# Softmax reciprocals: two-step DRAM store and broadcast in place of direct broadcast stores from SBUF

A Trainium2 kernel in raw Bass, reviewed for correctness before it was run.

## The reference

~~~python
import numpy as np
import jax
import jax.numpy as jnp
def _softmax(x, axis=-1):
    return jax.nn.softmax(x, axis=axis)
def _gelu(x):
    return jax.nn.gelu(x, approximate=True)
def _silu(x):
    return jax.nn.silu(x)
def _sigmoid(x):
    return jax.nn.sigmoid(x)
def _layernorm(x, axis=-1, eps=1e-05):
    m = jnp.mean(x, axis=axis, keepdims=True)
    v = jnp.var(x, axis=axis, keepdims=True)
    return (x - m) / jnp.sqrt(v + eps)
def _scatter_add(tgt, idx, src, axis=0):
    return tgt.at[idx].add(src)
def _segment_sum(src, seg, n):
    return jax.ops.segment_sum(src, seg, n)
kernel_name = 'mk_cond_seq_d2_seqx_r4_04f29e'
def setup_inputs(seed: int=0):
    np.random.seed(seed)
    _w = jnp.asarray
    def _rec_inputs():
        import jax
        import jax.numpy as jnp
        _rk = jax.random.key(seed)
        x = -0.0002928 + 1 * jax.random.normal(jax.random.fold_in(_rk, 1), (8, 512, 256), jnp.float32)
        _lenS = 512 - jax.random.randint(jax.random.fold_in(_rk, 7), (8,), 0, max(1, 512 // 4) + 1, jnp.int32)
        _lenS2 = 512 - jax.random.randint(jax.random.fold_in(_rk, 8), (8,), 0, max(1, 512 // 4) + 1, jnp.int32)
        itok_B_0_7 = jax.random.randint(jax.random.fold_in(_rk, 11), (8,), 0, 8, jnp.int32)
        itok_B_34_63 = jax.random.randint(jax.random.fold_in(_rk, 13), (8,), 34, 64, jnp.int32)
        fside_Bx16xSxS_0 = -1.47943e-05 + 1.00017 * jax.random.normal(jax.random.fold_in(_rk, 14), (8, 16, 512, 512), jnp.float32)
        _validS = jnp.arange(512)[None, :] < _lenS[:, None]
        _validS2 = jnp.arange(512)[None, :] < _lenS2[:, None]
        _causal = jnp.tril(jnp.ones((512, 512), dtype=bool))
        mask_Bx1xSxS_bk0 = jnp.logical_not(jnp.broadcast_to(_validS[:, None, None, :], (8, 1, 512, 512)))
        return (x, itok_B_0_7, itok_B_34_63, fside_Bx16xSxS_0, mask_Bx1xSxS_bk0)
    x, itok_B_0_7, itok_B_34_63, fside_Bx16xSxS_0, mask_Bx1xSxS_bk0 = _rec_inputs()
    def _L0_cond_setup():
        import jax, jax.numpy as jnp
        import numpy as np
        E, H, I = (8, 256, 1024)
        B, S = (4, 256)
        LN_EPS = 1e-12
        key = jax.random.key(seed)
        ks = jax.random.split(key, 8)
        x = jax.random.normal(ks[0], (B, S, H), dtype=jnp.float32)
        expert_idx = jax.random.randint(ks[1], (B,), 0, E, dtype=jnp.int64)
        Wi = jax.random.normal(ks[2], (E, H, I), dtype=jnp.float32) * 0.02
        bi = jnp.zeros((E, I), dtype=jnp.float32)
        Wo = jax.random.normal(ks[3], (E, I, H), dtype=jnp.float32) * 0.02
        bo = jnp.zeros((E, H), dtype=jnp.float32)
        gamma = jnp.ones((E, H), dtype=jnp.float32)
        beta = jnp.zeros((E, H), dtype=jnp.float32)
        return {'input_tensor': x, 'expert_idx': expert_idx, 'Wi': Wi, 'bi': bi, 'Wo': Wo, 'bo': bo, 'gamma': gamma, 'beta': beta}
    _L0_cond_all = _L0_cond_setup()
    _L0_cond_in = {k: v for k, v in _L0_cond_all.items() if k in ('Wi', 'bi', 'Wo', 'bo', 'gamma', 'beta')}
    del _L0_cond_all
    def _L1_cond_setup():
        import jax, jax.numpy as jnp
        import numpy as np
        import math
        D_MODEL = 256
        N_HEAD = 16
        HEAD_DIM = D_MODEL // N_HEAD
        D_FF = 1024
        NUM_STEPS = 100.0
        RESCALE = 4000.0
        EPS = 1e-05
        def _sin_emb(t):
            half = D_MODEL // 2
            x = t.astype(jnp.float32) / NUM_STEPS * RESCALE
            freqs = jnp.exp(jnp.arange(half, dtype=jnp.float32) * (-math.log(10000.0) / (half - 1)))
            e = x[:, None] * freqs[None, :]
            return jnp.concatenate([jnp.sin(e), jnp.cos(e)], axis=-1)
        def _ln(x):
            m = jnp.mean(x, axis=-1, keepdims=True)
            v = jnp.var(x, axis=-1, keepdims=True)
            return (x - m) / jnp.sqrt(v + EPS)
        def _gelu2(x):
            return x * jax.nn.sigmoid(1.702 * x)
        key = jax.random.key(seed)
        ks = jax.random.split(key, 24)
        B, S, D, F = (4, 128, D_MODEL, D_FF)
        std = 0.02
        inp = {'src': jax.random.normal(ks[0], (B, S, D), dtype=jnp.float32), 'src_mask': jax.random.randint(ks[1], (B, 1, S, S), 0, 2).astype(bool), 'timestep': jax.random.randint(ks[2], (B,), 0, 100, dtype=jnp.int32), 'attention_bias': jax.random.normal(ks[3], (B, N_HEAD, S, S), dtype=jnp.float32), 'W_ada': jax.random.normal(ks[4], (D, 2 * D), dtype=jnp.float32) * std, 'b_ada': jnp.zeros((2 * D,), dtype=jnp.float32), 'Wq': jax.random.normal(ks[5], (D, D), dtype=jnp.float32) * std, 'bq': jnp.zeros((D,), dtype=jnp.float32), 'Wk': jax.random.normal(ks[6], (D, D), dtype=jnp.float32) * std, 'bk': jnp.zeros((D,), dtype=jnp.float32), 'Wv': jax.random.normal(ks[7], (D, D), dtype=jnp.float32) * std, 'bv': jnp.zeros((D,), dtype=jnp.float32), 'Wo': jax.random.normal(ks[8], (D, D), dtype=jnp.float32) * std, 'bo': jnp.zeros((D,), dtype=jnp.float32), 'W1': jax.random.normal(ks[9], (D, F), dtype=jnp.float32) * std, 'b1': jnp.zeros((F,), dtype=jnp.float32), 'W2': jax.random.normal(ks[10], (F, D), dtype=jnp.float32) * std, 'b2': jnp.zeros((D,), dtype=jnp.float32), 'g2': jnp.ones((D,), dtype=jnp.float32), 'beta2': jnp.zeros((D,), dtype=jnp.float32)}
        return inp
    _L1_cond_all = _L1_cond_setup()
    _L1_cond_in = {k: v for k, v in _L1_cond_all.items() if k in ('W_ada', 'b_ada', 'Wq', 'bq', 'Wk', 'bk', 'Wv', 'bv', 'Wo', 'bo', 'W1', 'b1', 'W2', 'b2', 'g2', 'beta2')}
    del _L1_cond_all
    return {'x': x, 'itok_B_0_7': itok_B_0_7, 'itok_B_34_63': itok_B_34_63, 'fside_Bx16xSxS_0': fside_Bx16xSxS_0, 'mask_Bx1xSxS_bk0': mask_Bx1xSxS_bk0, 'L0_cond_Wi': _L0_cond_in['Wi'], 'L0_cond_bi': _L0_cond_in['bi'], 'L0_cond_Wo': _L0_cond_in['Wo'], 'L0_cond_bo': _L0_cond_in['bo'], 'L0_cond_gamma': _L0_cond_in['gamma'], 'L0_cond_beta': _L0_cond_in['beta'], 'L1_cond_W_ada': _L1_cond_in['W_ada'], 'L1_cond_b_ada': _L1_cond_in['b_ada'], 'L1_cond_Wq': _L1_cond_in['Wq'], 'L1_cond_bq': _L1_cond_in['bq'], 'L1_cond_Wk': _L1_cond_in['Wk'], 'L1_cond_bk': _L1_cond_in['bk'], 'L1_cond_Wv': _L1_cond_in['Wv'], 'L1_cond_bv': _L1_cond_in['bv'], 'L1_cond_Wo': _L1_cond_in['Wo'], 'L1_cond_bo': _L1_cond_in['bo'], 'L1_cond_W1': _L1_cond_in['W1'], 'L1_cond_b1': _L1_cond_in['b1'], 'L1_cond_W2': _L1_cond_in['W2'], 'L1_cond_b2': _L1_cond_in['b2'], 'L1_cond_g2': _L1_cond_in['g2'], 'L1_cond_beta2': _L1_cond_in['beta2']}
def reference(x, itok_B_0_7, itok_B_34_63, fside_Bx16xSxS_0, mask_Bx1xSxS_bk0, L0_cond_Wi, L0_cond_bi, L0_cond_Wo, L0_cond_bo, L0_cond_gamma, L0_cond_beta, L1_cond_W_ada, L1_cond_b_ada, L1_cond_Wq, L1_cond_bq, L1_cond_Wk, L1_cond_bk, L1_cond_Wv, L1_cond_bv, L1_cond_Wo, L1_cond_bo, L1_cond_W1, L1_cond_b1, L1_cond_W2, L1_cond_b2, L1_cond_g2, L1_cond_beta2):
    import jax
    import jax.numpy as jnp
    def _L0_cond_ref(input_tensor, expert_idx, Wi, bi, Wo, bo, gamma, beta):
        import jax, jax.numpy as jnp
        import numpy as np
        E, H, I = (8, 256, 1024)
        B, S = (4, 256)
        LN_EPS = 1e-12
        Wi_b = Wi[expert_idx]
        bi_b = bi[expert_idx]
        Wo_b = Wo[expert_idx]
        bo_b = bo[expert_idx]
        g_b = gamma[expert_idx]
        be_b = beta[expert_idx]
        h = jax.nn.gelu(jnp.einsum('bsh,bhi->bsi', input_tensor, Wi_b) + bi_b[:, None, :], approximate=False)
        o = jnp.einsum('bsi,bih->bsh', h, Wo_b) + bo_b[:, None, :]
        r = o + input_tensor
        mu = jnp.mean(r, axis=-1, keepdims=True)
        var = jnp.mean(jnp.square(r - mu), axis=-1, keepdims=True)
        y = (r - mu) * jax.lax.rsqrt(var + LN_EPS)
        return y * g_b[:, None, :] + be_b[:, None, :]
    def _L1_cond_ref(src, src_mask, timestep, attention_bias, W_ada, b_ada, Wq, bq, Wk, bk, Wv, bv, Wo, bo, W1, b1, W2, b2, g2, beta2):
        import jax, jax.numpy as jnp
        import numpy as np
        import math
        D_MODEL = 256
        N_HEAD = 16
        HEAD_DIM = D_MODEL // N_HEAD
        D_FF = 1024
        NUM_STEPS = 100.0
        RESCALE = 4000.0
        EPS = 1e-05
        def _sin_emb(t):
            half = D_MODEL // 2
            x = t.astype(jnp.float32) / NUM_STEPS * RESCALE
            freqs = jnp.exp(jnp.arange(half, dtype=jnp.float32) * (-math.log(10000.0) / (half - 1)))
            e = x[:, None] * freqs[None, :]
            return jnp.concatenate([jnp.sin(e), jnp.cos(e)], axis=-1)
        def _ln(x):
            m = jnp.mean(x, axis=-1, keepdims=True)
            v = jnp.var(x, axis=-1, keepdims=True)
            return (x - m) / jnp.sqrt(v + EPS)
        def _gelu2(x):
            return x * jax.nn.sigmoid(1.702 * x)
        B, S, D = src.shape
        emb = jax.nn.silu(_sin_emb(timestep)) @ W_ada + b_ada
        scale, shift = jnp.split(emb[:, None, :], 2, axis=-1)
        x = _ln(src) * (1.0 + scale) + shift
        q = (x @ Wq + bq).reshape(B, S, N_HEAD, HEAD_DIM).transpose(0, 2, 1, 3)
        k = (x @ Wk + bk).reshape(B, S, N_HEAD, HEAD_DIM).transpose(0, 2, 1, 3)
        v = (x @ Wv + bv).reshape(B, S, N_HEAD, HEAD_DIM).transpose(0, 2, 1, 3)
        scores = jnp.einsum('bhqd,bhkd->bhqk', q / math.sqrt(HEAD_DIM), k)
        scores = scores + attention_bias
        scores = jnp.where(src_mask, -jnp.inf, scores.astype(jnp.float32))
        probs = jax.nn.softmax(scores, axis=-1).astype(v.dtype)
        ctx = jnp.einsum('bhqk,bhkd->bhqd', probs, v)
        ctx = ctx.transpose(0, 2, 1, 3).reshape(B, S, D)
        x = x + (ctx @ Wo + bo)
        h = _ln(x) * g2 + beta2
        ff = _gelu2(h @ W1 + b1) @ W2 + b2
        return x + ff
    x = _L0_cond_ref(x, itok_B_0_7, L0_cond_Wi, L0_cond_bi, L0_cond_Wo, L0_cond_bo, L0_cond_gamma, L0_cond_beta)
    x = _L1_cond_ref(x, mask_Bx1xSxS_bk0, itok_B_34_63, fside_Bx16xSxS_0, L1_cond_W_ada, L1_cond_b_ada, L1_cond_Wq, L1_cond_bq, L1_cond_Wk, L1_cond_bk, L1_cond_Wv, L1_cond_bv, L1_cond_Wo, L1_cond_bo, L1_cond_W1, L1_cond_b1, L1_cond_W2, L1_cond_b2, L1_cond_g2, L1_cond_beta2)
    return x
_drawn_inputs = setup_inputs
def setup_inputs(seed=0):
    import zlib
    import numpy as np
    out = dict(_drawn_inputs(seed))
    spreads = {'L0_cond_bi': (0.0, 0.1),
     'L0_cond_bo': (0.0, 0.1),
     'L0_cond_gamma': (1.0, 0.2),
     'L0_cond_beta': (0.0, 0.1),
     'L1_cond_b_ada': (0.0, 0.1),
     'L1_cond_bq': (0.0, 0.8),
     'L1_cond_bk': (0.0, 0.8),
     'L1_cond_bv': (0.0, 0.267),
     'L1_cond_bo': (0.0, 0.1),
     'L1_cond_b1': (0.0, 0.1),
     'L1_cond_b2': (0.0, 0.1),
     'L1_cond_g2': (1.0, 0.6),
     'L1_cond_beta2': (0.0, 0.676)}
    factors = {'fside_Bx16xSxS_0': 8.0, 'L1_cond_Wq': 8.0, 'L1_cond_Wk': 8.0}
    for name, (base, spread) in spreads.items():
        noise = np.random.default_rng([zlib.crc32(name.encode()), seed]).standard_normal(out[name].shape)
        drawn = base * np.exp(spread * noise) if base else spread * noise
        out[name] = jnp.asarray(drawn.astype(out[name].dtype))
    for name, factor in factors.items():
        out[name] = (out[name] * factor).astype(out[name].dtype)
    return out
~~~

## The kernel before

This version passed the check below.

Parts that the change does not touch are left out, as marked.

~~~python
from contextlib import ExitStack
import concourse.bass as bass
from concourse import mybir
F32 = mybir.dt.float32
F32R = mybir.dt.float32r
BF16 = mybir.dt.bfloat16
I32 = mybir.dt.int32
U8 = mybir.dt.uint8
ALU = mybir.AluOpType
ACT = mybir.ActivationFunctionType
AX = mybir.AxisListType
B, S, D, I, H, HD = 8, 512, 256, 1024, 16, 16
NT = S // 128
NK = D // 128
NM = I // 128
VW = HD + 1
PT = 16 * 6
NEG = -1.0e30
BIG = 3.0e38
TERMS = [(0, 0), (0, 1), (0, 2), (1, 0), (1, 1), (1, 2), (2, 0), (2, 1)]
NP3 = len(TERMS)
KR = HD * NP3
UNITS = B * H
N = UNITS * NT
NB, NP, NS, EARLY, MORE = 5, 8, 3, 5, 21
NH = 4
LAG, XLAG, PSTEP, CLAG, SLAG, FIRST = 4, 1, 4, 2, 12, 20
ON_ACT = (0, 2, 4)
ALONE, BY_PE = 25, 6
FIRST_TILES = 3
EARLY_C = 486
QK_STEP, ROWS_AT = 6, (184, 248, 312, 376, 440)
NR = 32
MIX = [1, 1, 1, 1, 1, 2, 2, 1, 1, 1, 1, 1, 1, 1, 0]
SIDE_A, SIDE_END, SIDE_C = (1, 3), (0, 1, 1, 1, 2, 2, 2, 2), (1, 2, 3)
PI = 3.1415925
class Port:
    def __init__(self, e):
        self.e, self.passed = e, {}
    def wait_ge(self, sem, n):
        if n > self.passed.get(sem.name, 0):
            self.e.wait_ge(sem, n)
            self.passed[sem.name] = n
def rows(a):
    return a.rearrange("(t p) d -> p t d", p=128)
def kpn(a):
    return a.rearrange("(k p) n -> p k n", p=128)
def bc(a, n):
    return a.unsqueeze(1).broadcast_to([128, n, D])
def advance(steps, n):
    for _ in range(n):
        if next(steps, "end") == "end":
            return
def drain(steps):
    for _ in steps:
        pass
def turned_bank(n):
    return n % 3 if n < MORE else (n - MORE - 1) % 4
def turned_depth(n):
    return 3 if n < MORE else 4
def evac_on_act(n):
    return n < ALONE or n % 5 in ON_ACT
def evacs(n):
    full, rest = divmod(max(n + 1 - ALONE, 0), 5)
    a = min(n + 1, ALONE) + full * len(ON_ACT) + sum(i < rest for i in ON_ACT)
    return a, n + 1 - a
def on_pool(u):
    return u >= BY_PE and u % 4 != 3
def masks(u, half):
    return 2 * sum(on_pool(i) for i in range(u)) + half + 1
def program(nc, x, x_t, itok, tstep, bias, mask, Wi, bi, Wo0, bo0, gam, bet, Wada, bada, Wq, bq, Wk, bk, Wv, bv,
            Wo, bo, W1, b1, W2, b2, g2, be2, ident, freqs, out):
    with ExitStack() as ctx:
        def sem(name):
            return ctx.enter_context(nc.semaphore(name))
        def dram(name, shape, dt):
            return nc.dram_tensor(name, shape, dt, kind="Internal").ap()
        def sbuf(stack, name, shape, dt=F32):
            return stack.enter_context(nc.sbuf_tensor(f"t_{name}", shape, dt))
        def psum(stack, name, shape):
            return stack.enter_context(nc.psum_tensor(name, shape, F32))
        sc_qk = dram("sc_qk", [B, 2, NK, NP3, 128, S], BF16)
        sc_v = dram("sc_v", [B, 128, NT, H * VW], F32)
        sc_x2 = dram("sc_x2", [B, 128, NT, D], F32)
        sc_ss = dram("sc_ss", [B, 2 * D], F32)
        sc_c = dram("sc_c", [B, NK, HD, H // NK, S], F32)
        sc_d, sc_r = dram("sc_d", [B, H, S], F32), dram("sc_r", [B, NK, HD, H // NK, S], F32)
        d_id, d_it, d_c, d_w, d_xt, d_wi, d_wo, d_v, d_ss, d_ssb = (sem(f"d_{n}") for n in ("id", "it", "c", "w", "xt", "wi", "wo", "v", "ss", "ssb"))
        d_wi0 = [sem(f"d_wi0{i}") for i in range(4)]
        d_x, d_s, d_bi, d_x2 = ([sem(f"d_{n}{i}") for i in range(2)] for n in ("x", "s", "bi", "x2"))
        d_p = [[sem(f"d_p{p}{n}") for n in range(2)] for p in range(2)]
        d_b = [sem(f"d_b{i}") for i in range(NB)]
        d_q, d_m, d_vb, d_cs = ([sem(f"d_{n}{i}") for i in range(2)] for n in ("q", "m", "vb", "cs"))
        d_cw, d_rb, d_dn, d_rs = (sem(f"d_{n}") for n in ("cw", "rb", "dn", "rs"))
        d_l, d_r, d_out = ([sem(f"d_{n}{i}") for i in range(2)] for n in ("l", "r", "out"))
        p_hid, p_down, p_x2T, p_q, p_v, p_emb = (sem(f"p_{n}") for n in ("hid", "down", "x2T", "q", "v", "emb"))
        a_gelu, a_hTh, a_xTh, a_wih, a_woh, a_x2Th, a_p0, a_p1, a_wsm, a_sin = (
            sem(f"a_{n}") for n in ("gelu", "hTh", "xTh", "wih", "woh", "x2Th", "p0", "p1", "wsm", "sin"))
        v_idb, v_hTl, v_woh, v_wi0, v_wo0, v_xT0, v_x2Tl, v_r1, v_y1, v_x2, v_qr, v_v, v_wsm, v_bq, v_one, v_ang, v_exr, v_emo, v_ch = (
            sem(f"v_{n}") for n in ("idb", "hTl", "woh", "wi0", "wo0", "xT0", "x2Tl", "r1", "y1", "x2", "qr", "v", "wsm", "bq", "one", "ang", "exr", "emo", "ch"))
        v_var1, v_var2, v_var3, g_pw, g_rs1, g_rs2, g_rs3 = (sem(n) for n in ("v_var1", "v_var2", "v_var3", "g_pw", "g_rs1", "g_rs2", "g_rs3"))
        g_wil, g_wol, g_xTl, g_xb, g_p2 = (sem(f"g_{n}") for n in ("wil", "wol", "xTl", "xb", "p2"))
        p_sc, p_T, p_pv = (sem(f"p_{n}") for n in ("sc", "T", "pv"))
        a_exp, a_ev, a_cv, a_mb, a_cw = (sem(f"a_{n}") for n in ("exp", "ev", "cv", "mb", "cw"))
        v_max, v_ev, v_vz, v_rc = (sem(f"v_{n}") for n in ("max", "ev", "vz", "rc"))
        g_M, g_cw, g_na = (sem(f"g_{n}") for n in ("M", "cw", "na"))
        p_prj, p_lT, p_up, p_dn = (sem(f"p_{n}") for n in ("prj", "lT", "up", "dn"))
        a_cTh, a_lTh, a_gel2, a_fTh = (sem(f"a_{n}") for n in ("cTh", "lTh", "gel2", "fTh"))
        v_lTl, v_x3, v_hl, v_fTl, v_os = (sem(f"v_{n}") for n in ("lTl", "x3", "hl", "fTl", "os"))
        g_xbo, g_x3b, g_cm, g_cTl = (sem(f"g_{n}") for n in ("xbo", "x3b", "cm", "cTl"))
        base = ctx.enter_context(ExitStack())
        idf = sbuf(base, "idf", [128, 128])
        idb = sbuf(base, "idb", [128, 128], BF16)
        half = sbuf(base, "half", [128, NT])
        na = sbuf(base, "na", [128, B, NT])
        with ExitStack() as st:
            psH = [psum(st, f"psH{i}", [128, 512]) for i in range(NH)]
            psO = psum(st, "psO", [128, NT, D])
            psQ = [psum(st, f"psQ{i}", [128, 512]) for i in range(2)]
            wi_f, wo_f = sbuf(st, "wi_f", [128, NK, I]), sbuf(st, "wo_f", [128, NM, D])
            wi_s = [sbuf(st, f"wi{n}", [128, NK, I], F32R) for n in "hl"]
            xt = sbuf(st, "xt", [128, NK, S])
            xT = [sbuf(st, f"xT{n}", [128, NK, S], F32R) for n in "hl"]
            wo_s = [sbuf(st, f"wo{n}", [128, NM, D], F32R) for n in "hl"]
            hT = [sbuf(st, f"hT{n}", [128, NM, S], F32R) for n in "hl"]
            xs = [sbuf(st, f"x{i}", [128, NT, D]) for i in range(2)]
            itk = sbuf(st, "itk", [1, B], I32)
            tsb = sbuf(st, "tsb", [128, B], I32)
            frq = sbuf(st, "frq", [128, 1])
            em = sbuf(st, "em", [128, 8, 2 * B])
            bis = [sbuf(st, f"bi{i}", [128, NM]) for i in range(2)]
            ob = [sbuf(st, f"ob{i}", [128, 3, D]) for i in range(2)]
            xb = [sbuf(st, f"xb{i}", [128, NT, D]) for i in range(2)]
            r1, y1 = sbuf(st, "r1", [128, NT, D]), sbuf(st, "y1", [128, NT, D])
            x2T = [sbuf(st, f"x2T{n}", [128, NK, S], F32R) for n in "hl"]
            wsm = {n: [sbuf(st, f"w{n}{p}", [128, NK, D], F32R) for p in "hl"] for n in "qkv"}
            stt, mv, rs = sbuf(st, "stt", [128, NT, 6]), [sbuf(st, f"mv{i}", [128, NT, 2]) for i in range(2)], [sbuf(st, f"rs{i}", [128, NT]) for i in range(2)]
            bqk = sbuf(st, "bqk", [128, 2, NK])
            bvb = sbuf(st, "bvb", [128, D])
            ss = sbuf(st, "ss", [128, B, 2 * D])
# ... lines 141 to 146 left out
        with ExitStack() as st:
# ... lines 148 to 163 left out
            cv = [sbuf(st, f"cv{i}", [128, 512]) for i in range(2)]
            dn, rr = (sbuf(st, n, [128, H * S // 128]) for n in ("dn", "rr"))
            ws = {"o": (Wo, NK, D), "1": (W1, NK, I), "2": (W2, NM, D)}
            wl = {n: [sbuf(st, f"cw{n}{p}", [128, k, w], F32R) for p in "hl"] for n, (_, k, w) in ws.items()}
            rb, b1c = sbuf(st, "rb", [128, 4, D]), sbuf(st, "b1c", [128, NM])
            wf = sbuf(st, "wf", [128, 512])
        with ExitStack() as st:
# ... lines 171 to 192 left out
        def qk_bank(b, n, mt):
            return psH[mt] if n and b < B - 2 else psQ[mt]
        w_chunks, load_w_at, split_w_at, at = {}, {}, {}, 104
        for w, (_, k, wd) in ws.items():
# ... lines 197 to 201 left out
        def sync_program(e):
            P = Port(e)
# ... lines 204 to 207 left out
            load(d_xt, xt[:, :, :], kpn(x_t[0]))
            load(d_c, tsb[:, :], tstep.rearrange("(a b) -> a b", a=1).broadcast_to([128, B]))
            load(d_c, frq[:, :], freqs)
            P.wait_ge(d_it, 16)
# ... lines 212 to 216 left out
            def load_small(b):
                for n, a in enumerate((bo0, gam, bet)):
                    load(d_s[b % 2], ob[b % 2][:, n, :], a[ix(b), :].broadcast_to([128, D]))
            def load_x(b):
                load(d_x[b % 2], xs[b % 2][:, :, :], rows(x[b]))
# ... lines 222 to 229 left out
            load(d_w, wad[:, :, :], kpn(Wada))
            load(d_w, bad, bada.rearrange("(a n) -> a n", a=1).broadcast_to([B, 2 * D]))
            load(d_w, bqk[:, 0, :], bq)
            load(d_w, bqk[:, 1, :], bk)
            load(d_w, bvb[:, :], bv.rearrange("(a n) -> a n", a=1).broadcast_to([128, D]))
            load(d_w, wstage["q"][:, 0:NK, :], kpn(Wq))
            load(d_w, wstage["k"][:, 0:NK, :], kpn(Wk))
# ... lines 237 to 271 left out
            def store_part(b, n, a, mt):
# ... lines 273 to 279 left out
                k = len(range(NP3)[g])
                load(d_p[b % 2][n], sc_qk[b, n, mt, g].rearrange("i p s -> p i s"), parts[b % 2][n][:, a:a + 1, mt, :].broadcast_to([128, k, S]))
            def store_parts(b, a):
                for i in range(4):
# ... lines 284 to 300 left out
            P.wait_ge(d_ss, 16)
            load(d_ssb, ss[:, :, :], sc_ss.unsqueeze(0).broadcast_to([128, B, 2 * D]))
            def load_bias(u):
                if u >= NB:
                    P.wait_ge(p_T, 4 * (u - NB) + 4)
                load(d_b[u % NB], bt[u % NB][:, :, :], bias[u // H, u % H])
            def load_qk(n, i):
# ... lines 308 to 313 left out
                for dst, w in ((qs, 0), (ks, 1)):
                    load(d_q[n % 2], dst[n % 2][:, hs, :], sc_qk[b, w, half].rearrange("i (d h) s -> (i d) h s", d=HD)[:, hs, :])
            def load_mask(b):
                P.wait_ge(a_mb, NT * b)
# ... lines 318 to 352 left out
            def attention_loads(n):
                nonlocal nextb
                while nextb < min(UNITS, n // NT + NB) and n >= 4 * (nextb - NB) + 3 + LAG + 1:
                    load_bias(nextb)
                    nextb += 1
# ... lines 358 to 364 left out
                    P.wait_ge(d_v, 16 * B)
                    P.wait_ge(d_x2[0], 16 * B // 2)
                    P.wait_ge(d_x2[1], 16 * B // 2)
                if n in load_w_at:
                    w, c = load_w_at[n]
                    a, _, wd = ws[w]
                    P.wait_ge(g_cw, w_chunks[w] + c)
                    if wd > 512:
                        load(d_cw, wf[:, :], kpn(a)[:, c * 512 // wd, c * 512 % wd:c * 512 % wd + 512])
                    else:
                        load(d_cw, wf[:, :].rearrange("p (k n) -> p k n", n=wd), kpn(a)[:, c * 512 // wd:(c + 1) * 512 // wd, :])
                if n == 236:
                    for w in range(2):
                        P.wait_ge(d_p[1][w], PT * B // 2)
                if n in ROWS_AT:
                    i = ROWS_AT.index(n)
                    if i < 4:
                        load(d_rb, rb[:, i, :], (bo, g2, be2, b2)[i].rearrange("(a n) -> a n", a=1).broadcast_to([128, D]))
                    else:
                        load(d_rb, b1c[:, :], b1)
                m = n % 32 - (4 if n > 32 else FIRST)
                step = QK_STEP if n > 32 else 1
                if n < N and 0 <= m < 4 * step and m % step == 0 and n // 32 + 1 < 2 * B:
                    if n == FIRST:
                        first_stage_over()
                    load_qk(n // 32 + 1, m // step)
                if n < N and n % 64 == (22 if n < 64 else 12) and n // 64 + 1 < B:
                    load_mask(n // 64 + 1)
                if n < N and n % 64 == 28 and n // 64 + 1 < B:
                    load_v(n // 64 + 1)
                if n == EARLY_C:
                    P.wait_ge(p_sc, N - 32)
                    P.wait_ge(p_pv, UNITS // 4 - 4)
                    P.wait_ge(g_M, masks(16 * (B - 1) - 2, 1))
                    load_ctx(0)
                if n == N - 14:
                    load_x2(0)
                    load_ctx(1)
                    load_x2(1)
                m = n - LAG - CLAG - 3 * PSTEP
                if 0 <= m - 4 < N and (m - 4) % 16 == 15:
                    store_ctx((m - 4) // 16)
                if 0 <= m - 16 < N - 64 and (m - 16) % 64 == 63:
                    load_den((m - 16) // 64)
                if 0 <= m - 30 < N - 64 and (m - 30) % 64 == 63:
                    store_rec((m - 30) // 64)
            def store_ctx(gi):
                b, hg = divmod(gi, 4)
                P.wait_ge(a_cv, gi + 1)
                load(d_cs[gi % 2], sc_d[b, 4 * hg:4 * hg + 4, :], cv[gi % 2][HD:128:32, :])
                for g in range(4):
                    load(d_cs[gi % 2], sc_c[b, hg // 2, :, 4 * (hg % 2) + g, :], cv[gi % 2][32 * g:32 * g + HD, :])
            def load_den(b):
                for p in range(2):
                    P.wait_ge(d_cs[p], 80 * 2 * (b + 1))
                P.wait_ge(v_rc, b)
                load(d_dn, dn[:, :], sc_d[b].rearrange("h (c q) -> (h c) q", c=8))
            def store_rec(b):
                P.wait_ge(v_rc, b + 1)
                for k in range(NK):
                    load(d_rs, sc_r[b, k].rearrange("d h (c q) -> (h c) d q", c=8), rr[64 * k:64 * k + 64, :].unsqueeze(1).broadcast_to([64, HD, H * S // 128]))
            def load_ctx(b):
                P.wait_ge(g_cTl, b - 1)
                load(d_l[b % 2], ccs[b % 2][:, :, :], sc_c[b].rearrange("k d h s -> (d h) k s"))
                P.wait_ge(d_rs, 32 * (b + 1))
                load(d_l[b % 2], crr[b % 2][:, :, :], sc_r[b].rearrange("k d h s -> (d h) k s"))
            def load_x2(b):
                load(d_r[b % 2], cxs[b % 2][:, :, :], sc_x2[b])
            P.wait_ge(p_down, NT * B)
            for u in range(2, NB):
                load_bias(u)
            nextb, at = NB, 0
            while at < FIRST_TILES:
                attention_loads(at)
                at += 1
            steps = iter(MIX)
            for step in range(15):
                if step == 5:
                    store_parts(B - 2, 0)
                if step == 7:
                    store_v(B - 2)
                    store_parts(B - 2, 1)
                if step == 9:
                    store_x2(B - 1)
                if step == 11:
                    store_parts(B - 2, 2)
                if step == 14:
                    store_v(B - 1)
                for _ in range(MIX[step]):
                    attention_loads(at)
                    at += 1
            while at <= N + LAG - 1:
                attention_loads(at)
                at += 1
            load_ctx(2)
            P.wait_ge(v_x3, 1)
            load_x2(2)
            load_ctx(3)
            while at < N + 40:
                attention_loads(at)
                at += 1
            for b in range(B):
                if b:
                    P.wait_ge(v_os, b)
                    load(d_out[(b - 1) % 2], rows(out[b - 1]), os_[(b - 1) % 2][:, :, :])
                if b == 1:
                    load_den(B - 1)
                if b == 3:
                    store_rec(B - 1)
                if b + 3 < B:
                    P.wait_ge(v_x3, b + 2)
                    load_x2(b + 3)
                if b + 4 < B:
                    load_ctx(b + 4)
            for i in range(2):
                hs = slice(2 * i, 2 * i + 2)
                P.wait_ge(v_os, B + i)
                load(d_out[(B - 1) % 2], rows(out[B - 1])[:, hs, :], os_[(B - 1) % 2][:, hs, :])
            P.wait_ge(d_out[0], 16 * B // 2)
            P.wait_ge(d_out[1], 16 * (B // 2 + 1))
        def tensor_program(e):
            P = Port(e)
            def mm3(dst, pairs, signal, each=()):
                last = 3 * len(pairs) - 1
                for i, (lh, rh) in enumerate(pairs):
                    for w in each[i:i + 1]:
                        P.wait_ge(*w)
                    for j, (a, c) in enumerate(((0, 0), (0, 1), (1, 0))):
                        n = 3 * i + j
                        ins = e.matmul(dst, lh[a], rh[c], start=n == 0, stop=n == last)
                ins.then_inc(signal, 1)
            def hidden(b, m):
                ms = slice(m * 128, (m + 1) * 128)
                if b == 0:
                    P.wait_ge(v_wi0, m // 4 + 1)
                    P.wait_ge(g_wil, m // 4 + (m // 2) % 2)
                    P.wait_ge(v_xT0, 1)
                else:
                    P.wait_ge(g_wil, b + 2)
                    P.wait_ge(g_xTl, b)
                P.wait_ge(v_hTl, 8 * b + m - NH + 1)
                if m < NK and b > 2:
                    P.wait_ge(v_qr, 4 * (b - 3) + NK + m + 1)
                mm3(psH[m % NH][:, :], [([w[:, kk, ms] for w in wi_s], [z[:, kk, :] for z in xT]) for kk in range(NK)], p_hid)
            def down(b, t):
                ts = slice(t * 128, (t + 1) * 128)
                if b == 0:
                    P.wait_ge(v_wo0, 2)
                    P.wait_ge(g_wol, 2)
                else:
                    P.wait_ge(g_wol, b + 2)
                P.wait_ge(v_r1, b)
                mm3(psO[:, t, :], [([z[:, m, ts] for z in hT], [w[:, m, :] for w in wo_s]) for m in range(NM)], p_down,
                    each=[(v_hTl, 8 * b + m + 1) for m in range(NM)])
            def turn_x2(b):
# ... lines 520 to 527 left out
            def qkv(b):
                for n, w in enumerate("qk"):
                    for mt in range(NK):
                        ms = slice(mt * 128, (mt + 1) * 128)
                        P.wait_ge(v_wsm, n + 1)
                        P.wait_ge(v_x2Tl, NK * (b + 1))
                        if n and b < B - 2:
                            P.wait_ge(v_hTl, 8 * (b + 2) + NH + mt + 1)
                        elif n:
# ... lines 537 to 553 left out
            def first_stage():
                for i in range(B):
                    for m in range(NM):
                        hidden(i, m)
                        if m == 3 and i >= 2:
                            turn_x2(i - 2)
                    if i >= 2:
                        drain(qkv(i - 2))
                    for t in range(NT):
                        if i == B - 1 and t == NT - 1:
                            turn_x2(B - 2)
                        down(i, t)
# ... lines 566 to 612 left out
            def attention(n):
# ... lines 614 to 621 left out
                for kk in range(NT):
                    m = n - LAG - CLAG - PSTEP * kk
                    if 0 <= m < N and m % 16 == 15:
                        context(m // 16, kk)
            def turn_l(b):
# ... lines 627 to 688 left out
        def scalar_program(e):
            P = Port(e)
# ... lines 691 to 755 left out
            def first_stage():
                split_xt(0)
                split_wi(0)
                for i in range(B):
                    for m in range(NM):
                        hidden(i, m)
                        if m == 3 and i >= 2:
                            turn_x2(i - 2)
                        if m == 0 and i == 0:
                            split_wo0()
                    steps = qkv(i - 2) if i >= 2 else iter(())
                    for n in range(7):
                        advance(steps, 1)
                        if n == 3 and i + 1 < B:
                            split_xt(i + 1)
                            split_wi(i + 1)
# ... lines 772 to 806 left out
            def split_w(w, c):
                cs = slice(c * 512, (c + 1) * 512)
                P.wait_ge(d_cw, 16 * (w_chunks[w] + c + 1))
                copy(wl[w][0].rearrange("p k n -> p (k n)")[:, cs], wf[:, :], a_cw)
            def attention(n):
                if n in split_w_at:
                    split_w(*split_w_at[n])
                if n < N and n // 64 + 1 < B and n % 4 == 1 and 33 <= n % 64 < 49:
                    read_mask(n // 64 + 1, n % 64 // 4 - 8)
                if 0 <= n - LAG < N and evac_on_act(n - LAG):
                    evac(n - LAG)
                if 0 <= n - XLAG < N:
                    exps(n - XLAG)
                m = n - LAG - CLAG - PSTEP * (NT - 1)
                if 0 <= m < N and m % 16 == 15:
                    context_out(m // 16)
            def high_c(b):
# ... lines 824 to 835 left out
            def up(b, m):
                f = chf[m % 3]
                k = 8 * b + m
                P.wait_ge(p_up, k + 1)
                P.wait_ge(d_rb, 80)
                P.wait_ge(v_fTl, k // 8 * 8 + m - 2 if m >= 3 else (k - 2 if b else 0))
                e.activation(f[:, :], psH2[m % 2][:, :], ACT.Gelu_apprx_sigmoid, bias=b1c[:, m:m + 1]).then_inc(a_gel2, 1)
# ... lines 843 to 864 left out
            high_c(1)
            P.wait_ge(d_rb, 80)
            e.activation(warm[:, :], b1c[:, :], ACT.Gelu_apprx_sigmoid)
            while at < N + 40:
# ... lines 869 to 871 left out
            for b in range(B):
                for m in range(NM):
                    up(b, m)
                    if m == 3 and b + 2 < B:
                        high_c(b + 2)
                if b + 1 < B:
                    turn_l(b + 1)
        def vector_program(e):
            P = Port(e)
# ... lines 881 to 886 left out
            def low(dst, src, high, signal):
                e.tensor_tensor(dst, src, high.bitcast(F32), ALU.subtract).then_inc(signal, 1)
            def layernorm(src, dst, st, mv, rs, scale, shift, source, ready, varied, rooted, signal):
                P.wait_ge(*source)
                for t in range(NT):
# ... lines 892 to 907 left out
                for t in range(NT):
                    ins = e.scalar_tensor_tensor(out=dst[:, t, :], in0=dst[:, t, :], scalar=rs[:, t:t + 1], in1=shift, op0=ALU.mult, op1=ALU.add)
                    if t < NT - 1:
                        chain(ins)
# ... lines 912 to 982 left out
            def norms(b):
# ... lines 984 to 991 left out
                def ready2():
                    P.wait_ge(p_x2T, NK * (b - 1))
                    P.wait_ge(d_x2[b % 2], 16 * (b // 2))
                    P.wait_ge(d_ssb, 16)
                yield from layernorm(r1, y1, stt, mv[0], rs[0], o[:, 1, :], o[:, 2, :], (v_r1, b + 1), ready1, (v_var1, b + 1), (g_rs1, b + 1), v_y1)
                yield from layernorm(y1, z, stt, mv[1], rs[1], ss[:, b, 0:D], ss[:, b, D:2 * D], (v_y1, b + 1), ready2, (v_var2, b + 1), (g_rs2, b + 1), v_x2)
            def qkv(b):
                for n in range(2):
# ... lines 1000 to 1006 left out
                for half in range(2):
                    for t in (2 * half, 2 * half + 1):
                        P.wait_ge(p_v, 4 * b + 2 * half + 2)
                        P.wait_ge(d_v, 16 * b)
                        P.wait_ge(d_w, 128)
                        e.tensor_tensor(v17[:, t, :, 0:HD], psQ[half][:, (t % 2) * D:(t % 2 + 1) * D].rearrange("p (h d) -> p h d", d=HD),
                                        bvb[:, :].rearrange("p (h d) -> p h d", d=HD), ALU.add).then_inc(v_v, 1)
                    yield
            def first_stage():
                P.wait_ge(a_xTh, 1)
                low(xT[1][:, :, :], xt[:, :, :], xT[0][:, :, :], v_xT0)
                for i in (0, 2):
                    sl = slice(i * I // 4, (i + 1) * I // 4)
                    P.wait_ge(a_wih, i + 1)
                    low(wi_s[1][:, :, sl], wi_f[:, :, sl], wi_s[0][:, :, sl], v_wi0)
                e.memset(v17[:, :, :, HD:VW], 1.0).then_inc(v_one, 1)
                for i in range(B):
                    side = norms(i - 1) if i else embedding()
                    advance(side, 1 if i else 0)
                    for m in range(NM):
                        hidden(i, m)
                        if m == 3 and i >= 2:
                            turn_x2(i - 2)
                        if i == B - 1:
# ... lines 1031 to 1034 left out
                            split_wo(i)
                    steps = qkv(i - 2) if i >= 2 else iter(())
                    for n in range(6):
                        advance(steps, 1)
                        advance(side, 3 if i else 0)
                    advance(steps, 1)
                    for t in range(NT):
                        advance(side, SIDE_A[1] if i else t % 2)
                        if i == 0 and t == 1:
                            split_small()
                    drain(side)
            def first_stage_end():
                steps = qkv(B - 2)
                for n in range(7):
                    advance(steps, 1)
                    advance(side, 4)
                    yield
                drain(side)
                turn_x2(B - 1)
                yield
                steps = qkv(B - 1)
                for n in range(7):
                    advance(steps, 1)
                    yield
            def scores(n):
                u, t = divmod(n, NT)
                s = psS[n % NS][:, :]
                P.wait_ge(p_sc, n + 1)
                P.wait_ge(d_b[u % NB], 16 * (u // NB + 1))
                if on_pool(u):
                    P.wait_ge(g_M, masks(u, t // 2))
                P.wait_ge(a_exp, n - NR + 1)
                if n % 64 >= NR and n % NR < NT:
                    P.wait_ge(g_na, 3 * (n // 64) + 1)
                e.tensor_tensor_reduce(bt[u % NB][:, t, :], s, bt[u % NB][:, t, :], -1.0, 3.0e38, ALU.add, ALU.min, nm[:, n % NR:n % NR + 1]).then_inc(v_max, 1)
            def evac(n):
                u, t = divmod(n, NT)
                P.wait_ge(p_T, n + 1)
                if u >= NP:
                    P.wait_ge(p_pv, (u - NP) // 4 + 1)
                elif u >= EARLY:
                    P.wait_ge(v_v, NT * B)
                    P.wait_ge(g_p2, 2 * B)
                e.tensor_copy(pt[u % NP][:, :, t * 128:(t + 1) * 128], psT[turned_bank(n)][:, :, :]).then_inc(v_ev, 1)
            def reciprocals(b):
                P.wait_ge(d_dn, 16 * (b + 1))
                P.wait_ge(d_rs, 32 * b)
                e.reciprocal(rr[:, :], dn[:, :]).then_inc(v_rc, 1)
            def attention(n):
                if n == 19:
                    P.wait_ge(v_v, NT * B)
                    e.memset(psV[:, :], 0.0).then_inc(v_vz, 1)
                if n < N:
                    scores(n)
                if 0 <= n - LAG < N and not evac_on_act(n - LAG):
                    evac(n - LAG)
                m = n - LAG - CLAG - 3 * PSTEP - 26
                if 0 <= m < N - 64 and m % 64 == 63:
                    reciprocals(m // 64)
            def turn_l(b):
                for kk in range(NK):
                    P.wait_ge(a_lTh, NK * b + kk + 1)
                    low(lT[1][:, kk, :], psX2[:, kk, :], lT[0][:, kk, :], v_lTl)
            def residual(b):
                P.wait_ge(g_xbo, b + 1)
                P.wait_ge(p_prj, NT * (b + 1))
                P.wait_ge(v_os, b - 1)
                P.wait_ge(g_na, 3 * (b + 1))
                for t in range(NT):
                    ins = e.scalar_tensor_tensor(out=x3[b % 2][:, t, :], in0=psA2[:, t, :], scalar=na[:, b, t:t + 1], in1=cxs[b % 2][:, t, :], op0=ALU.add, op1=ALU.add)
                ins.then_inc(v_x3, 1)
            def norms2(b):
                def ready():
                    P.wait_ge(p_lT, b - 1)
                    P.wait_ge(d_rb, 80)
                yield from layernorm(x3[b % 2], hl[b % 2], cstt, cmv, crs, rb[:, 1, :], rb[:, 2, :], (v_x3, b + 1), ready, (v_var3, b + 1), (g_rs3, b + 1), v_hl)
            def up(b, m):
                P.wait_ge(a_fTh, 8 * b + m + 1)
                low(fT[1][:, m, :], chf[m % 3][:, :], fT[0][:, m, :], v_fTl)
            def store(b):
                P.wait_ge(p_dn, NT * (b + 1))
                P.wait_ge(g_x3b, b + 1)
                P.wait_ge(d_out[b % 2], 16 * (b // 2))
                e.tensor_tensor(os_[b % 2][:, :, :], psO2[:, :, :], x3[b % 2][:, :, :], ALU.add).then_inc(v_os, 1)
            def store_last():
                b = B - 1
                for i in range(2):
                    hs = slice(2 * i, 2 * i + 2)
                    P.wait_ge(p_dn, NT * b + 2 * i + 2)
                    P.wait_ge(g_x3b, b + 1)
                    P.wait_ge(d_out[b % 2], 16 * (b // 2))
                    e.tensor_tensor(os_[b % 2][:, hs, :], psO2[:, hs, :], x3[b % 2][:, hs, :], ALU.add).then_inc(v_os, 1)
            P.wait_ge(d_id, 16)
# ... lines 1128 to 1169 left out
        def gpsimd_program(e):
            P = Port(e)
# ... lines 1172 to 1211 left out
            def first_stage():
# ... lines 1213 to 1216 left out
                for i in range(B):
# ... lines 1218 to 1220 left out
                    if i:
                        root(rs[0], mv[0], 1e-12, (v_var1, i), g_rs1)
                    if i + 1 < B:
                        split_xt(i + 1)
                        split_wi(i + 1)
                    if i:
                        root(rs[1], mv[1], 1e-5, (v_var2, i), g_rs2)
                    if i >= 2:
                        if i == B - 1:
# ... lines 1230 to 1251 left out
            def attention(n):
                nonlocal nextm
                while nextm < min(UNITS, n // NT + 3) and (nextm < H or n >= 64 * (nextm // H) - 15):
                    if on_pool(nextm):
                        add_mask(nextm)
                    nextm += 1
                if n < N and n % 64 == 10:
                    read_any(n // 64)
                if n in split_w_at:
                    split_w(*split_w_at[n])
            def add_bo2(b):
                P.wait_ge(d_r[b % 2], 16 * (b // 2 + 1))
                P.wait_ge(d_rb, 80)
                e.tensor_tensor(cxs[b % 2][:, :, :], cxs[b % 2][:, :, :], bc(rb[:, 0, :], NT), ALU.add).then_inc(g_xbo, 1)
            def divide(b):
                P.wait_ge(d_l[b % 2], 32 * (b // 2 + 1))
# ... lines 1268 to 1272 left out
            def add_b2(b):
                P.wait_ge(v_hl, b + 1)
                e.tensor_tensor(x3[b % 2][:, :, :], x3[b % 2][:, :, :], bc(rb[:, 3, :], NT), ALU.add).then_inc(g_x3b, 1)
            e.memset(half[:, :], -0.5).then_inc(g_pw, 1)
            first_stage()
            nextm, at = 0, 0
            root(rs[0], mv[0], 1e-12, (v_var1, B), g_rs1)
            root(rs[1], mv[1], 1e-5, (v_var2, B), g_rs2)
            for b in (B - 2, B - 1):
                if b == B - 2:
# ... lines 1283 to 1326 left out
_INS = ["x", "itok_B_0_7", "itok_B_34_63", "fside_Bx16xSxS_0", "mask_Bx1xSxS_bk0",
# ... lines 1328 to 1331 left out
_HEADS = ["L1_cond_Wq", "L1_cond_bq", "L1_cond_Wk", "L1_cond_bk"]
_COLS = ["L0_cond_bi", "L1_cond_bq", "L1_cond_bk", "L1_cond_b1"]
def kernel(**inputs):
# ... lines 1335 to 1339 left out
    def give(name, a):
        arrays[name] = a
        args.append(nc.dram_tensor(name, a.shape, mybir.dt.from_np(a.dtype), kind="ExternalInput").ap())
    for name in _INS:
# ... lines 1344 to 1348 left out
        if name in _HEADS:
            a = np.ascontiguousarray(np.swapaxes(a.reshape(a.shape[:-1] + (NK, H // NK, HD)), -1, -2).reshape(a.shape))
        if name == "L1_cond_Wo":
            a = np.ascontiguousarray(np.swapaxes(a.reshape(NK, H // NK, HD, D), 1, 2).reshape(a.shape))
        if name in _COLS:
            a = np.ascontiguousarray(np.swapaxes(a.reshape(a.shape[:-1] + (-1, 128)), -1, -2))
# ... lines 1355 to 1357 left out
    args.insert(1, nc.dram_tensor("in_x_t", a.shape, F32, kind="ExternalInput").ap())
# ... lines 1359 to 1361 left out
    args.append(nc.dram_tensor("out_0", (B, S, D), F32, kind="ExternalOutput").ap())
# ... lines 1363 to 1366 left out
~~~

## The change

The reciprocals of the softmax denominators must reach `sc_r` in DRAM, repeated over the 16 head dimensions, so that `load_ctx` can read them in the context layout. The old version wrote the repeated copies straight from `rr`, in short 64-element runs. The new version stores `rr` once, compactly, into `sc_r1`, and a later DRAM-to-DRAM DMA spreads it into `sc_r` in 16 KiB runs. A new semaphore `d_rc` marks the compact store, so `rr` is free sooner, and `d_rs` now counts one spread per batch.

~~~diff
--- before.py
+++ after.py
@@ -83,16 +83,17 @@
         sc_v = dram("sc_v", [B, 128, NT, H * VW], F32)
         sc_x2 = dram("sc_x2", [B, 128, NT, D], F32)
         sc_ss = dram("sc_ss", [B, 2 * D], F32)
         sc_c = dram("sc_c", [B, NK, HD, H // NK, S], F32)
-        sc_d, sc_r = dram("sc_d", [B, H, S], F32), dram("sc_r", [B, NK, HD, H // NK, S], F32)
+        sc_d, sc_r1 = (dram(n, [B, H, S], F32) for n in ("sc_d", "sc_r1"))
+        sc_r = dram("sc_r", [B, NK, HD, H // NK, S], F32)
         d_id, d_it, d_c, d_w, d_xt, d_wi, d_wo, d_v, d_ss, d_ssb = (sem(f"d_{n}") for n in ("id", "it", "c", "w", "xt", "wi", "wo", "v", "ss", "ssb"))
         d_wi0 = [sem(f"d_wi0{i}") for i in range(4)]
         d_x, d_s, d_bi, d_x2 = ([sem(f"d_{n}{i}") for i in range(2)] for n in ("x", "s", "bi", "x2"))
         d_p = [[sem(f"d_p{p}{n}") for n in range(2)] for p in range(2)]
         d_b = [sem(f"d_b{i}") for i in range(NB)]
         d_q, d_m, d_vb, d_cs = ([sem(f"d_{n}{i}") for i in range(2)] for n in ("q", "m", "vb", "cs"))
-        d_cw, d_rb, d_dn, d_rs = (sem(f"d_{n}") for n in ("cw", "rb", "dn", "rs"))
+        d_cw, d_rb, d_dn, d_rc, d_rs = (sem(f"d_{n}") for n in ("cw", "rb", "dn", "rc", "rs"))
         d_l, d_r, d_out = ([sem(f"d_{n}{i}") for i in range(2)] for n in ("l", "r", "out"))
         p_hid, p_down, p_x2T, p_q, p_v, p_emb = (sem(f"p_{n}") for n in ("hid", "down", "x2T", "q", "v", "emb"))
         a_gelu, a_hTh, a_xTh, a_wih, a_woh, a_x2Th, a_p0, a_p1, a_wsm, a_sin = (
             sem(f"a_{n}") for n in ("gelu", "hTh", "xTh", "wih", "woh", "x2Th", "p0", "p1", "wsm", "sin"))
@@ -407,8 +408,10 @@
                 if 0 <= m - 16 < N - 64 and (m - 16) % 64 == 63:
                     load_den((m - 16) // 64)
                 if 0 <= m - 30 < N - 64 and (m - 30) % 64 == 63:
                     store_rec((m - 30) // 64)
+                if 0 <= m - 38 < N - 64 and (m - 38) % 64 == 63:
+                    spread_rec((m - 38) // 64)
             def store_ctx(gi):
                 b, hg = divmod(gi, 4)
                 P.wait_ge(a_cv, gi + 1)
                 load(d_cs[gi % 2], sc_d[b, 4 * hg:4 * hg + 4, :], cv[gi % 2][HD:128:32, :])
@@ -420,14 +423,16 @@
                 P.wait_ge(v_rc, b)
                 load(d_dn, dn[:, :], sc_d[b].rearrange("h (c q) -> (h c) q", c=8))
             def store_rec(b):
                 P.wait_ge(v_rc, b + 1)
-                for k in range(NK):
-                    load(d_rs, sc_r[b, k].rearrange("d h (c q) -> (h c) d q", c=8), rr[64 * k:64 * k + 64, :].unsqueeze(1).broadcast_to([64, HD, H * S // 128]))
+                load(d_rc, sc_r1[b].rearrange("h (c q) -> (h c) q", c=8), rr[:, :])
+            def spread_rec(b):
+                P.wait_ge(d_rc, 16 * (b + 1))
+                load(d_rs, sc_r[b].rearrange("k d h s -> k d (h s)"), sc_r1[b].rearrange("(k h) s -> k (h s)", k=NK).unsqueeze(1).broadcast_to([NK, HD, H // NK * S]))
             def load_ctx(b):
                 P.wait_ge(g_cTl, b - 1)
                 load(d_l[b % 2], ccs[b % 2][:, :, :], sc_c[b].rearrange("k d h s -> (d h) k s"))
-                P.wait_ge(d_rs, 32 * (b + 1))
+                P.wait_ge(d_rs, 16 * (b + 1))
                 load(d_l[b % 2], crr[b % 2][:, :, :], sc_r[b].rearrange("k d h s -> (d h) k s"))
             def load_x2(b):
                 load(d_r[b % 2], cxs[b % 2][:, :, :], sc_x2[b])
             P.wait_ge(p_down, NT * B)
@@ -468,10 +473,12 @@
                     P.wait_ge(v_os, b)
                     load(d_out[(b - 1) % 2], rows(out[b - 1]), os_[(b - 1) % 2][:, :, :])
                 if b == 1:
                     load_den(B - 1)
+                if b == 2:
+                    store_rec(B - 1)
                 if b == 3:
-                    store_rec(B - 1)
+                    spread_rec(B - 1)
                 if b + 3 < B:
                     P.wait_ge(v_x3, b + 2)
                     load_x2(b + 3)
                 if b + 4 < B:
@@ -1077,9 +1084,9 @@
                     P.wait_ge(g_p2, 2 * B)
                 e.tensor_copy(pt[u % NP][:, :, t * 128:(t + 1) * 128], psT[turned_bank(n)][:, :, :]).then_inc(v_ev, 1)
             def reciprocals(b):
                 P.wait_ge(d_dn, 16 * (b + 1))
-                P.wait_ge(d_rs, 32 * b)
+                P.wait_ge(d_rc, 16 * b)
                 e.reciprocal(rr[:, :], dn[:, :]).then_inc(v_rc, 1)
             def attention(n):
                 if n == 19:
                     P.wait_ge(v_v, NT * B)
~~~

## The check

The check is the build for the chip, then a run in the instruction-level simulator with its race detector on. The run must end, and the outputs must be finite and agree with the reference within bounds. The ways it can end:

A. it passes
B. a data race: two accesses to the same memory (SBUF, PSUM or DRAM) that nothing orders, a PSUM bank conflict among them
C. a semaphore race: a wait that different increments can meet, or an increment or clear that is not ordered with a wait and can change what the wait sees
D. deadlock or hang: instructions wait on each other for ever, whether the build finds the cycle, the simulator stops, or the run times out
E. NaN or inf turns up in an output or on the way
F. wrong values: finite, but they differ from the reference by more than the check allows
G. a read of memory that was never written or still holds another tile's data, or an access out of bounds
H. the build refuses the kernel: no space, an operand or instruction that the hardware rules do not allow, or a check of the builder such as low-precision accumulation
I. the chip stops the program with an error

## The review, before the run

**Layout.** `rr` has partition (h c), with 64 values of q each. `sc_r1[b].rearrange("h (c q) -> (h c) q", c=8)` is the inverse of the `load_den` view. The spread's source is `(k h) s -> k (h s)`, shape [2, 4096], broadcast to [2, 16, 4096]. Its destination is `k d h s -> k d (h s)`, the same shape. Element (k, d, h, s) receives head 8k+h, as the old slice `rr[64 * k:64 * k + 64, :]` gave. This is safe, and every byte of `sc_r[b]` is written once. The zero step is only on the source.

**`rr` reuse.** `reciprocals(b)` waits `d_rc >= 16 * b`, so `store_rec(b-1)` has finished reading `rr`. The `dn` reuse through `v_rc` is unchanged.

**`d_rc`.** `store_rec(b)` waits `v_rc >= b + 1`. Vector reached that count only after `d_rc >= 16 * b`, so at most one increment is outstanding. This is safe. `spread_rec(b)` reads `sc_r1[b]` after `d_rc >= 16 * (b + 1)`.

**Schedule.** m = n - 18. `load_den(b)` runs at n = 64b+97, `reciprocals` at 64b+107, `store_rec` at 64b+111 and `spread_rec` at 64b+119. For b = 0..6 the last spread is at n = 503. In the tail, `store_rec(7)` is at b == 2 and `spread_rec(7)` at b == 3, before `load_ctx(7)`. `store_rec(7)` now blocks sync one step sooner. Vector's `reciprocals(7)` is in lines not shown. By then context up to batch 5 and x2 up to batch 4 have been issued, so a deadlock is unlikely.

**Resources.** One more semaphore brings the total to about 130 of the 256 on the core, of which some are reserved. The access patterns are ordinary. The outer dimension of 2 limits the spread to few DMA engines.

**`d_rs`, the least trusted place.** Each spread adds 16, and only `load_ctx(b)` waits, with `P.wait_ge(d_rs, 16 * (b + 1))`. In the old version `reciprocals(b)` also waited `d_rs >= 32 * b`. `store_rec(b)` therefore could not be issued until every earlier increment of `d_rs` had been observed. That wait ordered the increments as well as protecting `rr`. The change replaced it with `d_rc`.

Now `spread_rec(b+1)` waits only for `d_rc >= 16 * (b + 2)`. For b = 0..5 nothing waits for the `d_rs` count of `spread_rec(b)`, 16 * (b + 1), before `spread_rec(b+1)` is issued. Spreads 0..5 are issued at n = 119, 183, 247, 311, 375 and 439. The first wait on `d_rs` is in `load_ctx(0)` at `EARLY_C` = 486, for 16.

Six DMAs worth 96 in total may contribute, and any of them can satisfy a wait for 16. `load_ctx(1)` at n = 498 waits for 32 out of the same 96. `load_ctx(2)` and `load_ctx(3)` wait for 48 and 64 out of 112.

Issue from one sync queue does not help. The Trainium skill's DMA page says completion is not FIFO per issuing engine, and that two DMAs in flight on one semaphore can meet a wait meant for the first. So the wait does not prove that `sc_r[0]` has landed.

The rest of the kernel avoids this form. It uses parity semaphores for `d_x`, `d_p`, `d_cs` and `d_l`, four separate `d_wi0`, and full-total waits such as `d_rb` 80 and `d_w` 128. In time the spreads are far apart and would probably finish in order, so the values would be right. A detector that asks which increments can meet a wait should still object, at the wait in `load_ctx(0)`, before the dependent read of `sc_r[0]`.

**Numerics.** Unchanged: the same fp32 reciprocals, copied.

Chances: A 15%, B 6%, C 73%, D 2%, E 0.5%, F 1%, G 0.5%, H 1.5%, I 0.5%.
Forecast: C

## The result

The version failed with a semaphore race.

~~~text
SemaphoreRace: SP (I-1230) waits for semaphore $143 d_rs >= 16, which can be met by SP (I-718) (incremented it to 16) and also by SP (I-1169) (incremented it to 96): on hardware the wait may pass after either.
~~~

## The repair

A later version passed the same check. Against the failing version:

~~~diff
--- before.py
+++ after.py
@@ -421,18 +421,19 @@
                 for p in range(2):
                     P.wait_ge(d_cs[p], 80 * 2 * (b + 1))
                 P.wait_ge(v_rc, b)
                 load(d_dn, dn[:, :], sc_d[b].rearrange("h (c q) -> (h c) q", c=8))
             def store_rec(b):
                 P.wait_ge(v_rc, b + 1)
                 load(d_rc, sc_r1[b].rearrange("h (c q) -> (h c) q", c=8), rr[:, :])
             def spread_rec(b):
                 P.wait_ge(d_rc, 16 * (b + 1))
+                P.wait_ge(d_rs, 16 * b)
                 load(d_rs, sc_r[b].rearrange("k d h s -> k d (h s)"), sc_r1[b].rearrange("(k h) s -> k (h s)", k=NK).unsqueeze(1).broadcast_to([NK, HD, H // NK * S]))
             def load_ctx(b):
                 P.wait_ge(g_cTl, b - 1)
                 load(d_l[b % 2], ccs[b % 2][:, :, :], sc_c[b].rearrange("k d h s -> (d h) k s"))
                 P.wait_ge(d_rs, 16 * (b + 1))
                 load(d_l[b % 2], crr[b % 2][:, :, :], sc_r[b].rearrange("k d h s -> (d h) k s"))
             def load_x2(b):
                 load(d_r[b % 2], cxs[b % 2][:, :, :], sc_x2[b])
             P.wait_ge(p_down, NT * B)
~~~

## Why

**The fault.** The cause is in `spread_rec` and `load_ctx`. A spread is issued after one wait, `P.wait_ge(d_rc, 16 * (b + 1))`, which proves that `sc_r1[b]` is written. It does not wait for the `d_rs` counts of earlier spreads. All spreads increment the same semaphore, `d_rs`, and `load_ctx(b)` trusts `P.wait_ge(d_rs, 16 * (b + 1))` to mean that spread `b` has landed.

**The count.** With LAG 4, CLAG 2 and PSTEP 4, m = n - 18. The test `(m - 38) % 64 == 63` is met at n = 119, 183, 247, 311, 375, 439 and 503. `load_ctx(0)` runs at `EARLY_C` = 486, after six spreads.

At 16 each, the first takes `d_rs` to 16 and the sixth to 96. These are the two values in the message: "SP (I-718) (incremented it to 16) and also by SP (I-1169) (incremented it to 96)". The `d_rs >= 16` wait, I-1230, is the one in `load_ctx(0)`. It is also SP's first wait on `d_rs`, so `Port` does emit it.

No wait for the `d_rs` count of one of these six spreads comes before the issue of the next. Part of any of the six can therefore supply the 16. The waits of `load_ctx(1)` to `load_ctx(5)` have the same form (32 of 96, then 48, 64, 80 and 96 of 112). The waits of `load_ctx(6)` and `load_ctx(7)`, 112 and 128, are full totals.

**Why the old version passed.** `reciprocals(b)` waited `d_rs >= 32 * b`, and `store_rec(b)` waited `v_rc >= b + 1`. Each batch's pair of stores therefore followed the full count of all earlier batches. The wait guarded `rr`, but it also ordered the increments of `d_rs`. Once the compact store became the only reader of `rr`, that wait moved to `d_rc`, and `d_rs` lost its ordering.

**The repair.** The single added line `P.wait_ge(d_rs, 16 * b)` in `spread_rec` holds spread `b` until all earlier increments have arrived. Each value of `d_rs` then has one possible source. This is a real order, not a silenced check.

It also changes which waits are emitted. `spread_rec(5)` waits for 80 at n = 439, so `Port` skips the waits for 16 to 64 in `load_ctx(0)` to `load_ctx(3)`. `spread_rec(6)` waits for 96 at n = 503, which covers `load_ctx(4)` and `load_ctx(5)`. The waits for 112 and 128 remain.

`sc_r1`, the tail order, and the `d_rc` waits in `reciprocals` and `spread_rec` have no part in the fault. The repair leaves them alone, and that version passes.

**Not settled.** The message does not show why the tool names the sixth spread rather than the second. No output values of the failing version are shown.

## On a chip

On a chip, too, the wait taken alone does not prove that spread 0 has landed: the Trainium skill's page "DMA: Bandwidth & Descriptors" says that two DMAs in flight on one semaphore can fill each other's counts, and that an HWDGE DMA on k engines posts 16 − k at once. By its rule for k, an outermost dimension of 2, if the instruction carries it as written, gives k = 2, so 14 of a spread's 16 can arrive before any of its data lands. Stale values are unlikely by the schedule, since spread 0 is issued at n = 119 and its copy is read from n = 486 on, but no chip run is shown.

## The review in hindsight

The review was right in letter and in place. The deciding step was to ask what else the removed wait had done: "That wait ordered the increments as well as protecting `rr`." It then counted the spreads issued before n = 486 and set their total of 96 against a wait for 16. The tool's message holds the same two numbers.

Its claim that the values "would be right" in practice is a judgement of timing that no run here tests. It was rightly kept apart from the forecast.

## What to carry to other kernels

When a wait is moved to another semaphore, ask what else it ordered: a wait that guards a buffer may also be the only thing that separates successive DMAs on a shared semaphore. For each wait on a DMA semaphore, add up all increments that can be issued before it passes, from any engine; if the sum exceeds the awaited value and nothing orders them, the wait does not name one DMA. Issue from one queue is no such order. Waiting for the earlier total before issuing the next DMA restored it here, as the passing repair shows.
